# A change to a kernel

A Trainium2 kernel in Tile. Each change is traced through the code before it is run; then its result is given, and at the end why.

## The inputs

From the reference program:

~~~python
kernel_name = 'mk_gps_d2_gnn_r8_40cd40'
~~~

The reference program's inputs, by name, type and shape:

~~~text
x: float32 [1250, 512]
src: int32 [40000]
dst: int32 [40000]
edge_attr_8: float32 [40000, 8]
L0_gnn_Wq: float32 [512, 512]
L0_gnn_bq: float32 [512]
L0_gnn_Wk: float32 [512, 512]
L0_gnn_bk: float32 [512]
L0_gnn_Wv: float32 [512, 512]
L0_gnn_bv: float32 [512]
L0_gnn_Wo: float32 [512, 512]
L0_gnn_bo: float32 [512]
L0_gnn_ln_att_g: float32 [512]
L0_gnn_ln_att_b: float32 [512]
L0_gnn_ln_ff_g: float32 [512]
L0_gnn_ln_ff_b: float32 [512]
L0_gnn_W1: float32 [1024, 512]
L0_gnn_b1: float32 [1024]
L0_gnn_W2: float32 [512, 1024]
L0_gnn_b2: float32 [512]
L0_mix_Wq: float32 [512, 8, 64]
L0_mix_bq: float32 [8, 64]
L0_mix_Wk: float32 [512, 8, 64]
L0_mix_bk: float32 [8, 64]
L0_mix_Wv: float32 [512, 8, 64]
L0_mix_bv: float32 [8, 64]
L0_mix_Wo: float32 [8, 64, 512]
L0_mix_bo: float32 [512]
L0_mix_ln1_scale: float32 [512]
L0_mix_ln1_bias: float32 [512]
L0_mix_W1: float32 [512, 256]
L0_mix_b1: float32 [256]
L0_mix_W2: float32 [256, 512]
L0_mix_b2: float32 [512]
L0_mix_ln2_scale: float32 [512]
L0_mix_ln2_bias: float32 [512]
L0_ffn_ln_g: float32 [512]
L0_ffn_ln_b: float32 [512]
L0_ffn_Wq: float32 [512, 512]
L0_ffn_Wk: float32 [512, 512]
L0_ffn_Wv: float32 [512, 512]
L0_ffn_Wo: float32 [512, 512]
L0_ffn_qn_g: float32 [64]
L0_ffn_kn_g: float32 [64]
L0_ffn_gate_W: float32 [512, 8]
L0_ffn_gate_b: float32 [8]
L0_ffn_W1: float32 [8, 512, 256]
L0_ffn_b1: float32 [8, 256]
L0_ffn_W2: float32 [8, 256, 512]
L0_ffn_b2: float32 [8, 512]
L1_gnn_W_gcn: float32 [512, 512]
L1_gnn_b_gcn: float32 [512]
L1_gnn_W_dense: float32 [512, 512]
L1_gnn_b_dense: float32 [512]
L1_mix_w_qkv: float32 [1536, 512]
L1_mix_w_proj: float32 [512, 512]
L1_mix_b_proj: float32 [512]
L1_mix_w_q: float32 [8, 64]
L1_mix_w_k: float32 [8, 64]
L1_ffn_w_q: float32 [512, 512]
L1_ffn_keys: float32 [8, 256, 2, 32]
L1_ffn_weight_down_embed: float32 [8192, 512]
L1_ffn_weight_up_embed: float32 [8192, 512]
~~~

## The kernel

This version passes the check below. Parts that the changes do not touch are left out, as marked.

~~~python
import math
from contextlib import ExitStack
import numpy as np
import concourse.bass as bass
import concourse.tile as tile
from concourse import mybir
from concourse.masks import make_identity
from concourse._compat import with_exitstack
F32 = mybir.dt.float32
BF16 = mybir.dt.bfloat16
I32 = mybir.dt.int32
U32 = mybir.dt.uint32
AF = mybir.ActivationFunctionType
OP = mybir.AluOpType
AX = mybir.AxisListType
PSUM = bass.MemoryType.PSUM
DRAM = bass.MemoryType.DRAM
SYNC = mybir.DependencyInfo(mybir.DependencyClass.Sync, mybir.DependencyReason.DATA)
P = 128
N = 1250
NP = 1280
NT = NP // P
TAIL = N - (NT - 1) * P
C = 512
KC = C // P
H = 8
D = C // H
E = 40000
EF = E // P
EC = EF + 1
EREM = E - EF * P
B = 3
G = 2 * B
W3 = 3 * (H + 1)
CH = H + 1
NKEY = NP * NP
NB = -(-EC // B)
NROW = NKEY + (G + 1) * P
BIG = 1.0e30
LOWEST = -3.0e38
WSHIFT = 40.0
CHUNKS = ((0, 512), (512, 512), (1024, 256))
GROUPS = ((0, 4), (4, 4), (8, 2))
NEXP = 8
TOPK = 16
NKEYS = 256
# ... lines 47 to 51 left out
):
    COLS[_name] = (sum(n for _, n in COLS.values()), _n)
NCOL = sum(n for _, n in COLS.values())
# ... lines 55 to 58 left out
def tile_gps_layers(ctx: ExitStack, tc: tile.TileContext, a, out):
    nc = tc.nc
    const = ctx.enter_context(tc.tile_pool(name="const", bufs=1))
    s_psum = ctx.enter_context(ExitStack())
    psum = s_psum.enter_context(tc.tile_pool(name="psum", bufs=1, space=PSUM))
    dram = ctx.enter_context(tc.tile_pool(name="dram", bufs=1, space=DRAM))
    def ps_mm(shape=(P, 512), name="mm"):
        return psum.tile(list(shape), F32, tag="mm", bufs=3, name=name)
    def ps_pairs(name):
        return psum.tile([P, B, W3], F32, tag=name, bufs=2 if name == "even" else 1, name=name)
    def ps_tr(shape=(P, 512), name="tr"):
        return psum.tile(list(shape), F32, tag="tr", bufs=2, name=name)
    ident = const.tile([P, P], F32, name="ident")
    make_identity(nc, ident)
# ... lines 73 to 75 left out
    nc.gpsimd.iota(diff, pattern=[[1, P]], base=0, channel_multiplier=-1,
                   allow_small_or_imprecise_dtypes=True)
    tri_t = const.tile([P, P], F32, name="tri_t")
    nc.vector.tensor_scalar(tri_t, diff, 0.0, None, op0=OP.is_ge)
    identb = const.tile([P, P], BF16, name="identb")
    nc.vector.tensor_copy(identb, ident)
    onesb = const.tile([P, P], BF16, name="onesb")
    nc.vector.memset(onesb, 1.0)
    cspread = const.tile([P, 2, P], F32, name="cspread")
    nc.vector.memset(cspread, 0.0)
    for i in range(2):
        for e in range(2):
            r = 64 * i + 32 * e
            nc.vector.memset(cspread[r:r + 1, i, e * D:(e + 1) * D], 1.0)
    cmask = const.tile([P, P], F32, name="cmask")
    nc.vector.tensor_scalar(cmask, diff, 0.0, -BIG, op0=OP.is_gt, op1=OP.mult)
# ... lines 92 to 101 left out
    def load_w(pool, name, kc, n, tag="w", bufs=None, eng=nc.sync):
        t = pool.tile([P, kc, n], F32, tag=tag, name=name, bufs=bufs)
        eng.dma_start(t, a[name].rearrange("(c p) o -> p c o", p=P))
        return t
    def rsqrt(pool, v, shape, eps, name, tag="rs"):
        w = pool.tile(shape, F32, tag=tag + "w", name=name + "w")
        nc.vector.tensor_scalar_add(w, v, eps)
        s = pool.tile(shape, F32, tag=tag + "s", name=name + "s")
        nc.scalar.activation(s, w, AF.Sqrt)
        r = pool.tile(shape, F32, tag=tag + "r", name=name + "r")
        nc.vector.reciprocal(r, s)
        nc.vector.tensor_mul(s, r, r)
        nc.vector.tensor_mul(s, s, w)
        nc.vector.tensor_scalar(s, s, -0.5, 1.5, op0=OP.mult, op1=OP.add)
        nc.vector.tensor_mul(r, r, s)
        return r
    def norm_stats(pool, x_t, eps, name):
        st = pool.tile([P, 6], F32, tag="ln_st", name=name + "st")
        nc.vector.bn_stats(st, x_t)
        mv = pool.tile([P, 2], F32, tag="ln_mv", name=name + "mv")
        nc.vector.bn_aggr(mv, st)
        return mv[:, 0:1], rsqrt(pool, mv[:, 1:2], [P, 1], eps, name)
    def norm(pool, dst, x_t, eps, name):
        m, r = norm_stats(pool, x_t, eps, name)
        nc.vector.tensor_scalar(dst, x_t, m, r, op0=OP.subtract, op1=OP.mult)
    def norm_affine(pool, dst, x_t, eps, g, b, name):
        m, r = norm_stats(pool, x_t, eps, name)
        nc.vector.scalar_tensor_tensor(dst, x_t, m, g, op0=OP.subtract, op1=OP.mult)
        nc.vector.scalar_tensor_tensor(dst, dst, r, b, op0=OP.mult, op1=OP.add)
    def transposed(dst, tiles, t, gain=None, shift=None):
        ps = ps_tr((P, KC, P))
        for c in range(KC):
            nc.tensor.transpose(ps[:, c, :], tiles[:, c * P:(c + 1) * P], ident)
        to = dst[:, :, t * P:(t + 1) * P]
        if gain is None:
            nc.any.tensor_copy(to, ps)
        else:
            for c in range(KC):
                nc.vector.tensor_scalar(to[:, c, :], ps[:, c, :], col(gain, c), col(shift, c),
                                        op0=OP.mult, op1=OP.add)
    def mm(ps, pairs):
        for i, (l, r) in enumerate(pairs):
            nc.tensor.matmul(ps, lhsT=l, rhs=r, start=i == 0, stop=i == len(pairs) - 1)
    def node_mm(ps, xT, t, w, n0=0, n1=C):
        mm(ps, [(xT[:, c, t * P:(t + 1) * P], w[:, c, n0:n1]) for c in range(xT.shape[1])])
    def chan_mm(ps, w, m, xT, c0, cn):
        mm(ps, [(w[:, c, m * P:(m + 1) * P], xT[:, c, c0:c0 + cn]) for c in range(xT.shape[1])])
    adj = dram.tile([NROW, CH], F32, name="adj")
    key_d = dram.tile([EC, P], F32, name="key_d")
    cnt_d = dram.tile([NP, NP], F32, name="cnt_d")
# ... lines 152 to 158 stand in the diff
    s_edge = ctx.enter_context(ExitStack())
    pe = s_edge.enter_context(tc.tile_pool(name="edge", bufs=1, side="right"))
    s_tmp = ctx.enter_context(ExitStack())
    ptmp = s_tmp.enter_context(tc.tile_pool(name="edgetmp", bufs=1, side="right"))
    zrow = pe.tile([P, 1800], F32, name="zrow")
    nc.gpsimd.memset(zrow, 0.0)
    adj_p = adj[0:NKEY, :].rearrange("(p r) c -> p (r c)", p=P)
    step = 16 * 1800
    for z0 in range(0, NKEY * CH // P, step):
        nc.sync.dma_start(adj_p[:, z0:z0 + step].rearrange("p (a f) -> p a f", f=1800),
                            zrow[:, None, :].to_broadcast([P, 16, 1800]))
    nc.sync.dma_start(adj[NKEY:NROW, :].rearrange("(p r) c -> p (r c)", p=P), zrow[:, :(G + 1) * CH])
    def edge_column(name, src, width, dt, fill):
        t = ptmp.tile([P, EC, width] if width > 1 else [P, EC], dt, name=name)
        nc.vector.memset(t[:, EF], fill) if width > 1 else nc.vector.memset(t[:, EF:EC], fill)
        nc.scalar.dma_start(t[:, :EF], src[0:EF * P].rearrange(
            "(p j) k -> p j k" if width > 1 else "(p j) -> p j", j=EF))
        tail = src[EF * P:E]
        nc.scalar.dma_start(t[:EREM, EF] if width > 1 else t[:EREM, EF:EC],
                          tail if width > 1 else tail[:, None])
        return t
    src_i = edge_column("src_i", a["src"], 1, I32, 0)
    dst_i = edge_column("dst_i", a["dst"], 1, I32, 0)
    wgt = edge_column("wgt", a["edge_attr_8"], H, F32, -BIG)
    spare_i = pe.tile([P, G + 1], I32, name="spare_i")
    nc.gpsimd.iota(spare_i, pattern=[[P, G + 1]], base=NKEY, channel_multiplier=1)
# ... lines 185 to 196 stand in the diff
                            spare[:, None, :G].to_broadcast([P, EC // G, G]), op=OP.subtract)
    if whole < EC:
        nc.vector.tensor_tensor(keyrel[:, whole:], key[:, whole:], spare[:, :EC - whole], op=OP.subtract)
    for c0 in range(0, EC, P):
        cn = min(P, EC - c0)
        ps = ps_tr((P, P))
        nc.tensor.transpose(ps[:cn, :], key[:, c0:c0 + cn], ident)
        kt = ptmp.tile([P, P], F32, tag="kt", name="kt", bufs=2)
        nc.vector.tensor_copy(kt[:cn], ps[:cn, :])
        nc.scalar.dma_start(key_d[c0:c0 + cn, :], kt[:cn])
    mx = pe.tile([P, H], F32, name="mx")
    nc.vector.tensor_reduce(mx, wgt.rearrange("p j h -> p h j"), axis=AX.X, op=OP.max)
    ps = ps_tr((P, P))
    nc.tensor.transpose(ps[:H, :], mx, ident)
    mxt = pe.tile([H, 1], F32, name="mxt")
    nc.vector.tensor_reduce(mxt, ps[:H, :], axis=AX.X, op=OP.max)
    ps = ps_tr((P, P))
    nc.tensor.matmul(ps[:, :H], lhsT=mxt[:, 0:1].to_broadcast([H, P]), rhs=ident[:H, :H],
                     start=True, stop=True)
    nc.vector.tensor_scalar(mx, ps[:, :H], -1.0, WSHIFT, op0=OP.mult, op1=OP.add)
    nc.vector.tensor_tensor(wgt, wgt, mx[:, None, :].to_broadcast([P, EC, H]), op=OP.add)
    nc.scalar.activation(wgt, wgt, AF.Exp)
    w3 = pe.tile([P, EC, W3], BF16, name="w3")
    nc.gpsimd.memset(w3, 0.0)
    nc.gpsimd.memset(w3[:, :, H:H + 1], 1.0)
    for i in range(3):
        part = w3[:, :, i * CH:i * CH + H]
        nc.vector.tensor_copy(part, wgt)
        if i < 2:
            nc.vector.tensor_tensor(wgt, wgt, part, op=OP.subtract)
    upto = pe.tile([P, B, P], BF16, name="upto")
    nc.vector.memset(upto, 1.0)
    nc.vector.tensor_scalar(upto[:, B - 1, :], diff, 0.0, None, op0=OP.is_le)
    s_tmp.close()
    pew = s_edge.enter_context(tc.tile_pool(name="edgew", bufs=2, side="right"))
    scattered = []
    def scatter_edges():
        def load_keys(c0):
            cn = min(G + B, EC - c0)
            kr = pew.tile([P, (G + B) * P], F32, name="kr")
            queue = nc.scalar if c0 == 0 else nc.sync
# ... lines 238 to 240 left out
        def add_pairs(acc, eq, n, weights, start):
            for k in range(n):
                nc.tensor.matmul(acc[:, k, :], lhsT=eq[:, k * P:(k + 1) * P], rhs=weights,
                                 start=start and k == 0, stop=True, skip_group_check=True)
        def own(acc, kr, k0, c0, g, cnt, fresh):
            for c in range(g):
                n = (c + 1) * P
                eq = pew.tile([P, B * P], BF16, name="eq", bufs=3)
                nc.vector.scalar_tensor_tensor(
                    eq[:, :n], kr[:, k0 * P:k0 * P + n], key[:, c0 + c:c0 + c + 1],
                    upto[:, B - 1 - c:, :].rearrange("p c x -> p (c x)"), op0=OP.is_equal, op1=OP.mult,
                    accum_out=cnt[:, c:c + 1])
                add_pairs(acc, eq, c + 1, w3[:, c0 + c, :], fresh and c == 0)
        def across(acc, kr, k0, n, c0, g, weights, cnt, fresh):
            for c in range(g):
                eq = pew.tile([P, B * P], BF16, name="eqx", bufs=3)
                nc.vector.tensor_scalar(eq[:, :n * P], kr[:, k0 * P:(k0 + n) * P],
                                        key[:, c0 + c:c0 + c + 1], None, op0=OP.is_equal, op1=OP.add,
                                        accum_out=cnt[:, c:c + 1])
                add_pairs(acc, eq, n, weights(c), fresh and c == 0)
        def scatter(acc, cnt, c0, g, place):
            tot = pew.tile([P, B, CH], F32, name="tot", bufs=NB)
            nc.vector.tensor_reduce(tot[:, :g], acc[:, :g].rearrange("p c (t n) -> p c n t", t=3),
                                    axis=AX.X, op=OP.add)
            row = pew.tile([P, B], F32, name="row")
            nc.vector.scalar_tensor_tensor(row[:, :g], cnt[:, :g], 1.0, keyrel[:, c0:c0 + g],
                                           op0=OP.is_equal, op1=OP.mult)
            idx = pew.tile([P, B], I32, name="idx", bufs=NB)
            nc.vector.tensor_tensor(idx[:, :g], row[:, :g], spare[:, place:place + g], op=OP.add)
            near, cur = (scattered[-1] if scattered else []), []
            for c in range(g):
                st = nc.gpsimd.indirect_dma_start(
                    out=adj, out_offset=bass.IndirectOffsetOnAxis(ap=idx[:, c:c + 1], axis=0),
                    in_=tot[:, c, :], in_offset=None, compute_op=OP.add)
                for x in cur + near:
                    tc.declare_no_dep(st.ins, x.ins, reason="rows of a batch and of the one next to it differ")
                for x in (scattered[-2] if len(scattered) > 1 else []):
                    tc.add_manual_dep(st.ins, x.ins.name, SYNC, reason="rows of batches may agree")
                cur.append(st)
            scattered.append(cur)
        even = None
        for c0 in range(0, EC, G):
            g = min(B, EC - c0)
            o0 = c0 + g
            og = min(B, EC - o0)
            n0 = o0 + og
            ng = min(B, EC - n0)
            kr = load_keys(c0)
            acc = even or ps_pairs("even")
            cnt = pew.tile([P, B], F32, name="cnte")
            own(acc, kr, 0, c0, g, cnt, even is None)
# ... lines 292 to 294 left out
            scatter(acc, cnt, c0, g, 0)
            even = None
            if og:
                odd = ps_pairs("odd")
                own(odd, kr, g, o0, og, cnts[:, 1], True)
                if ng:
                    wx = pew.tile([P, B, W3], BF16, name="wx")
                    nc.vector.scalar_tensor_tensor(
                        wx[:, :og], cnts[:, 0, :og, None].to_broadcast([P, og, W3]), 0.0,
                        w3[:, o0:o0 + og, :], op0=OP.is_equal, op1=OP.mult)
                    even = ps_pairs("even")
                    across(even, kr, g + og, ng, o0, og, lambda c: wx[:, c, :], cnts[:, 2], True)
                cnt = pew.tile([P, B], F32, name="cnto")
                nc.vector.tensor_reduce(cnt[:, :og], cnts[:, :3 if ng else 2, :og].rearrange("p k c -> p c k"),
                                        axis=AX.X, op=OP.add)
                scatter(odd, cnt, o0, og, B)
            yield
    edges = scatter_edges()
    def pump(n):
        for _ in range(n):
            next(edges, None)
    with tc.tile_pool(name="mix", bufs=1) as pm, tc.tile_pool(name="mixw", bufs=2) as pw:
# ... lines 317 to 323 left out
        def row(name):
# ... lines 325 to 344 left out
        va = pm.tile([P, NT, H, D + 1], F32, tag="c", name="va")
        nc.gpsimd.memset(va[:, :, :, D:D + 1], 1.0)
        for t in range(NT):
            ps = ps_mm()
            node_mm(ps, xnT, t, wk)
            nc.vector.tensor_tensor(kp[:, t, :], ps, bke, op=OP.add)
            nc.vector.tensor_scalar_max(kp[:, t, :], kp[:, t, :], eps)
            ps = ps_mm()
            node_mm(ps, xnT, t, wv)
            nc.vector.tensor_tensor(va[:, t, :, :D], ps.rearrange("p (h d) -> p h d", h=H),
                                    row("mix_bv").rearrange("p (h d) -> p h d", h=H), op=OP.add)
            pump(1)
        kv = pm.tile([P, KC, 2, D + 1], F32, name="kv")
        nc.gpsimd.memset(kv, 0.0)
        for j in range(KC):
            ps = ps_mm((P, 2, D + 1), name="kvps")
            for t in range(NT):
                n = TAIL if t == NT - 1 else P
                nc.tensor.matmul(ps, lhsT=kp[:n, t, j * P:(j + 1) * P], rhs=va[:n, t, 2 * j:2 * j + 2, :],
                                 start=t == 0, stop=t == NT - 1)
            nc.any.tensor_copy(kv[:D, j, 0, :], ps[:D, 0, :])
            nc.any.tensor_copy(kv[D:, j, 1, :], ps[D:, 1, :])
            pump(1)
        wq = load_w(pm, "L0_mix_Wq", KC, C, bufs=2)
        qpT = pm.tile([P, KC, NP], F32, tag="c", name="qpT")
        for c0, cn in CHUNKS:
            for m in range(KC):
                ps = ps_mm()
# ... lines 373 to 376 left out
        wo = load_w(pm, "L0_mix_Wo", KC, C, bufs=2)
        w1 = load_w(pm, "L0_mix_W1", KC, 256, bufs=2)
        b2b = rows_bc(pm, a["gnn_rows"][2:3], 1, name="gnn_b2")[:, 0, :]
        nc.vector.tensor_tensor(b2b, row("ln2_b"), b2b, op=OP.add)
        h = pm.tile([P, NT, C], F32, tag="b", name="h")
        hT = pm.tile([P, KC, NP], F32, tag="a", name="hT")
        for t in range(NT):
            tc0 = slice(t * P, (t + 1) * P)
            at = pw.tile([P, H, D], F32, tag="at", name="at")
            rden = pw.tile([P, H], F32, tag="rden", name="rden")
            for i in range(2):
                ps = ps_mm((P, 4, D + 1), name="num")
# ... lines 389 to 391 left out
                nc.vector.reciprocal(rden[:, 4 * i:4 * i + 4], ps[:, :, D])
                nc.vector.tensor_tensor(at[:, 4 * i:4 * i + 4, :], ps[:, :, :D],
                                        rden[:, 4 * i:4 * i + 4, None].to_broadcast([P, 4, D]), op=OP.mult)
            aT = pw.tile([P, KC, P], F32, tag="aT", name="aT")
            transposed(aT, at.rearrange("p h d -> p (h d)"), 0)
            ps = ps_mm()
            node_mm(ps, aT, 0, wo)
            nc.vector.tensor_tensor(h[:, t, :], ps, xn[:, t, :], op=OP.add)
            nc.vector.tensor_tensor(h[:, t, :], h[:, t, :], row("mix_bo"), op=OP.add)
            norm_affine(pw, h[:, t, :], h[:, t, :], 1e-6, row("ln1_s"), row("ln1_b"), "ln1")
            transposed(hT, h[:, t, :], t)
            pump(1)
        w2 = load_w(pm, "L0_mix_W2", 2, C, bufs=2)
        hid = pm.tile([P, 2, NP], F32, tag="c", name="hid")
        for c0, cn in CHUNKS:
            for m in range(2):
                ps = ps_mm()
                chan_mm(ps[:, :cn], w1, m, hT, c0, cn)
                nc.scalar.activation(hid[:, m, c0:c0 + cn], ps[:, :cn], AF.Relu, bias=col("mix_b1", m))
            pump(1)
        for t in range(NT):
            x_t = load_x(t)
            ps = ps_mm()
            node_mm(ps, hid, t, w2)
            f = pw.tile([P, C], F32, tag="f", name="f")
            nc.vector.tensor_tensor(f, ps, h[:, t, :], op=OP.add)
            nc.vector.tensor_tensor(f, f, row("mix_b2"), op=OP.add)
            norm_affine(pw, f, f, 1e-6, row("ln2_s"), b2b, "ln2")
            nc.vector.tensor_tensor(f, f, x_t, op=OP.add)
            nc.sync.dma_start(xm_d[t * P:(t + 1) * P, :], f)
            pump(1)
    def half(e):
        return slice(e * D, (e + 1) * D)
    s_gkv = ctx.enter_context(ExitStack())
    pg = s_gkv.enter_context(tc.tile_pool(name="gkv", bufs=1))
    kT = pg.tile([P, KC, NP], F32, name="kT")
    va = pg.tile([P, NT, C], F32, name="gva")
    with tc.tile_pool(name="gqkv", bufs=2) as pq:
        gbv = rows_bc(pq, a["gnn_rows"][0:2], 2, name="gbv")
        wk = load_w(pq, "gnn_WkT", KC, C, bufs=3)
        wq = load_w(pq, "gnn_WqT", KC, C, bufs=3)
        wv = load_w(pq, "gnn_WvT", KC, C, bufs=3)
        zT = pq.tile([P, KC, NP], F32, name="zT", bufs=1)
        for t in range(NT):
            z = pq.tile([P, C], F32, tag="z", name="z")
            norm(pq, z, xn[:, t, :], 1e-5, "lnz")
            transposed(zT, z, t, "att_g", "att_b")
            xb = pq.tile([P, C], F32, tag="xb", name="xb")
            nc.vector.tensor_tensor(xb, xn[:, t, :], gbv[:, 1, :], op=OP.add)
            nc.scalar.dma_start(xb_d[t * P:(t + 1) * P, :], xb)
        for c0, cn in CHUNKS:
            for m in range(KC):
                ps = ps_mm()
                chan_mm(ps[:, :cn], wk, m, zT, c0, cn)
                nc.vector.tensor_scalar(kT[:, m, c0:c0 + cn], ps[:, :cn], col("gnn_bk", m), None, op0=OP.add)
                ps = ps_mm()
                chan_mm(ps[:, :cn], wq, m, zT, c0, cn)
                qs = pq.tile([P, 512], F32, tag="qs", name="qs", bufs=3)
                nc.scalar.activation(qs[:, :cn], ps[:, :cn], AF.Identity, bias=col("gnn_bq", m))
                nc.sync.dma_start(q_d[:, m, c0:c0 + cn], qs[:, :cn])
                pump(1)
        for t in range(NT):
            ps = ps_mm()
            node_mm(ps, zT, t, wv)
            nc.vector.tensor_tensor(va[:, t, :], ps, gbv[:, 0, :], op=OP.add)
            pump(1)
        pump(EC)
# ... lines 459 to 611 stand in the diff
        return psum.tile(list(shape), F32, tag="acc", bufs=2, name=name)
    pxn = ctx.enter_context(tc.tile_pool(name="xn2", bufs=1))
    X = ctx.enter_context(tc.tile_pool(name="X", bufs=1)).tile([P, NT, C], F32, name="X")
# ... lines 615 to 623 stand in the diff
        for c0, cn in CHUNKS:
            hT = pw.tile([P, 8, 512], F32, tag="hT", name="hT")
            for m in range(8):
                ps = ps_mm()
                chan_mm(ps[:, :cn], w1, m, zT, c0, cn)
                nc.scalar.activation(hT[:, m, :cn], ps[:, :cn], AF.Silu, bias=col("gnn_b1", m))
            for t in range(c0 // P, (c0 + cn) // P):
                xm = pw.tile([P, C], F32, tag="xm", name="xm", bufs=3)
                nc.scalar.dma_start(xm, xm_d[t * P:(t + 1) * P, :])
                ps = ps_mm()
                node_mm(ps, hT, t - c0 // P, w2)
                nc.vector.tensor_tensor(X[:, t, :], ps, X[:, t, :], op=OP.add)
                nc.vector.tensor_tensor(X[:, t, :], X[:, t, :], xm, op=OP.add)
    with tc.tile_pool(name="fy", bufs=1) as py:
        yT = py.tile([P, KC, NP], F32, name="yT")
        s_psum.close()
        with (tc.tile_pool(name="fatt", bufs=1) as pf, tc.tile_pool(name="fattw", bufs=2) as pw,
              tc.tile_pool(name="fpsum", bufs=1, space=PSUM) as psum):
            def ps_pair(name):
                return psum.tile([P, 2, 512], F32, tag="pair", bufs=2, name=name)
            wk = load_w(pf, "L0_ffn_Wk", KC, C, bufs=3)
            wv = load_w(pf, "L0_ffn_Wv", KC, C, bufs=3)
            wq = load_w(pf, "L0_ffn_Wq", KC, C, bufs=3)
            gains = pf.tile([P, 2], F32, name="gains")
            g0 = COLS["qn_g"][0]
            for e in range(2):
                nc.sync.dma_start(gains[e * D:(e + 1) * D, :], a["cols"][:D, g0:g0 + 2])
            nc.vector.tensor_scalar_mul(gains, gains, 8.0)
            hxT = pxn.tile([P, KC, NP], F32, tag="xn", name="hxT")
            qT = pf.tile([P, KC, NP], F32, name="fqT")
            kT = pf.tile([P, KC, NP], F32, name="fkT")
            va = pf.tile([P, NT, C], F32, name="fva")
            sh = pf.tile([P, KC, NP], BF16, name="fsh")
            svs = [pf.tile([P, KC, 2, D], BF16, name=f"fsv{i}") for i in range(2)]
            for sv in svs:
                nc.gpsimd.memset(sv, 0.0)
            def unit_heads(dst, t, w, gain, name):
                ps = psum.tile([P, C], F32, tag="mm", bufs=1, name="mm")
                node_mm(ps, hxT, t, w)
                sq = pw.tile([P, C], F32, tag="sq", name="sq")
                nc.scalar.activation(sq, ps, AF.Square)
                ss = pw.tile([P, H], F32, tag="ss", name="ss")
                nc.vector.tensor_reduce(ss, sq.rearrange("p (h d) -> p h d", h=H), axis=AX.X, op=OP.add)
                r = rsqrt(pw, ss, [P, H], 1e-12, name, tag="l2")
                u = pw.tile([P, H, D], F32, tag="u", name="u")
                nc.vector.tensor_tensor(u, ps.rearrange("p (h d) -> p h d", h=H),
                                        r[:, :, None].to_broadcast([P, H, D]), op=OP.mult)
                pt = ps_pair("ut")
                for m in range(KC):
                    nc.tensor.transpose(pt[:, 0, m * P:(m + 1) * P],
                                        u[:, 2 * m:2 * m + 2, :].rearrange("p h d -> p (h d)"), ident)
                nc.scalar.activation(dst[:, :, t * P:(t + 1) * P],
                                     pt[:, 0, :].rearrange("p (m n) -> p m n", m=KC), AF.Copy, scale=gain)
            for t in range(NT):
                z = pw.tile([P, C], F32, tag="z", name="z")
                norm(pw, z, X[:, t, :], 1e-5, "lna")
                norm(pw, z, z, 1e-5, "lnb")
                pt = ps_pair("hx")
                for c in range(KC):
                    nc.tensor.transpose(pt[:, 0, c * P:(c + 1) * P], z[:, c * P:(c + 1) * P], ident)
                for c in range(KC):
                    nc.vector.tensor_scalar(hxT[:, c, t * P:(t + 1) * P], pt[:, 0, c * P:(c + 1) * P],
                                            col("hx_g", c), col("hx_b", c), op0=OP.mult, op1=OP.add)
                ps = ps_pair("v")
                node_mm(ps[:, 0, :], hxT, t, wv)
                nc.scalar.copy(va[:, t, :], ps[:, 0, :])
                unit_heads(kT, t, wk, gains[:, 1:2], "kn")
                unit_heads(qT, t, wq, gains[:, 0:1], "qn")
            wo = load_w(pf, "L0_ffn_Wo", KC, C, bufs=3)
            def half(e):
                return slice(e * D, (e + 1) * D)
            def find_max(t):
                groups = [(k0, min(512, (t + 1) * P - k0)) for k0 in range(0, (t + 1) * P, 512)]
                ng = len(groups) + 1
                mxc = pw.tile([P, H, ng], F32, tag=f"mxc{ng}", name="mxc")
                for m in range(KC):
                    for i, (k0, kn) in enumerate(groups):
                        st = ps_pair("sc")
                        for e in range(2):
                            nc.tensor.matmul(st[:, e, :kn], lhsT=qT[half(e), m, t * P:(t + 1) * P],
                                             rhs=kT[half(e), m, k0:k0 + kn], start=True, stop=True)
                        last = i == len(groups) - 1
                        n = kn - P if last else kn
                        if n:
                            nc.vector.tensor_reduce(mxc[:, 2 * m:2 * m + 2, i], st[:, :, :n],
                                                    axis=AX.X, op=OP.max)
                        if last:
                            for e in range(2):
                                junk = pw.tile([P, P], BF16, tag="junk", name="junk")
                                for x in ([ng - 1] if n else [i, ng - 1]):
                                    nc.vector.tensor_tensor_reduce(
                                        out=junk, in0=st[:, e, n:kn], in1=cmask, scale=1.0, scalar=LOWEST,
                                        op0=OP.add, op1=OP.max, accum_out=mxc[:, 2 * m + e, x:x + 1])
                mx = pw.tile([P, H], F32, tag="mx", name="mx")
                nc.vector.tensor_reduce(mx, mxc, axis=AX.X, op=OP.max)
                sv = svs[t % 2]
                hi = sv[:, :, :, 0]
                mv = mx.rearrange("p (m e) -> p m e", m=KC)
                nc.vector.tensor_scalar_mul(hi, mv, -1.0)
                nc.vector.scalar_tensor_tensor(sv[:, :, :, 1], mv, -1.0, hi, op0=OP.mult, op1=OP.subtract)
                pt = psum.tile([P, KC, P], BF16, tag="mm", bufs=1, name="shT")
                for m in range(KC):
                    nc.tensor.transpose(pt[:, m, :], sv[:, m].rearrange("p e d -> p (e d)"), identb)
                nc.scalar.copy(sh[:, :, t * P:(t + 1) * P], pt)
            def attend(c0, cn):
                attT = pw.tile([P, KC, 512], F32, tag="attT", name="attT", bufs=1)
                jn = (c0 + cn) // P
                for g in range(2):
                    av = [psum.tile([P, 512], F32, tag="av", bufs=2, name="av") for _ in range(2)]
                    dn = psum.tile([P, 512], F32, tag="dn", bufs=1, name="dn")
                    for j in range(jn):
                        s0 = max(c0, j * P)
                        n = c0 + cn - s0
                        es = []
                        for i in range(2):
                            m = 2 * g + i
                            st = ps_pair("st")
# ... lines 741 to 746 left out
                            ex = pw.tile([P, 2, 512], F32, tag="ex", name="ex", bufs=4)
# ... lines 748 to 753 left out
                        to = slice(s0 - c0, cn)
                        for i in range(2):
                            for e in range(2):
                                hd = 2 * (2 * g + i) + e
# ... lines 758 to 764 left out
                    rd = pw.tile([P, 512], F32, tag="rd", name="rd")
                    nc.vector.reciprocal(rd[:, :cn], dn[:, :cn])
                    for i in range(2):
                        bc = psum.tile([P, 512], F32, tag="mm", bufs=1, name="bc")
                        nc.tensor.matmul(bc[:, :cn], lhsT=cspread[:, i, :], rhs=rd[:, :cn],
                                         start=True, stop=True)
                        bs = pw.tile([P, 512], F32, tag="bs", name="bs")
# ... lines 772 to 781 left out
        psum = s_psum.enter_context(tc.tile_pool(name="psum2", bufs=1, space=PSUM))
        with tc.tile_pool(name="moe", bufs=1) as pf, tc.tile_pool(name="moew", bufs=2) as pw:
# ... lines 784 to 807 left out
            for e in range(NEXP):
# ... lines 809 to 812 left out
                for c0, cn in CHUNKS:
                    hT = pw.tile([P, 2, 512], F32, tag="hT", name="hT", bufs=3)
                    for m in range(2):
                        ps = ps_mm()
                        chan_mm(ps[:, :cn], w1, m, yT, c0, cn)
                        nc.scalar.activation(hT[:, m, :cn], ps[:, :cn], AF.Gelu_apprx_tanh,
                                             bias=col("moe_b1", 2 * e + m))
# ... lines 820 to 824 left out
    with tc.tile_pool(name="l1", bufs=1) as pl, tc.tile_pool(name="l1w", bufs=2) as pw:
# ... lines 826 to 841 left out
        ps = ps_mm()
# ... lines 843 to 921 left out
        ps = ps_tr((P, NT))
# ... lines 923 to 940 left out
    with tc.tile_pool(name="peer", bufs=1) as pl, tc.tile_pool(name="peerw", bufs=2) as pw:
# ... lines 942 to 946 left out
        tiles = {}
# ... lines 948 to 967 left out
        def choose(t):
# ... lines 969 to 971 left out
            for r in range(4):
                for i in range(2):
                    hd = 4 * i + r
# ... lines 975 to 983 left out
            sc = pw.tile([P, H, TOPK, TOPK], F32, tag="sc", name="sc")
# ... lines 985 to 987 left out
        def weigh_experts(t):
            qT, sc = tiles.pop(t)
# ... lines 990 to 994 left out
            ex = pw.tile([P, H, NKEYS], F32, tag="ex", name="ex")
# ... lines 996 to 1001 left out
            den = pw.tile([P, H], F32, tag="den", name="den")
# ... lines 1003 to 1032 left out
def laid_out(i):
# ... lines 1034 to 1037 left out
    def half(x):
        y = np.zeros((P, 1), np.float32)
        y[:D, 0] = x
        return y
# ... lines 1042 to 1091 left out
~~~

## The check

Each version is built for the chip and then run in the instruction-level simulator with its race detector on. The run must end, and the outputs must be finite and agree with the reference within bounds. A version can fail by a data race, a semaphore race, a deadlock, NaN or inf, wrong values, a read of memory that it has not written, or a refusal by the build. The simulator fills memory that was never written with NaN and refuses most reads of bytes that still belong to an earlier tile. Tile gives a tile its slot at its first write; tiles of one tag take their slots in the order in which the code first writes them, while other ready work may be reordered; a deadlock over slots is found when the kernel is built. The race detector takes semaphore waits and drains, with what follows from them, as order. Queue order serves between TensorE's matmuls and transposes, except in the row-tile case below; on another engine it does not order a compute instruction's write after an earlier compute instruction's read, whatever the distance. It also counts as data races, when nothing orders them, two engines on one PSUM bank and 32-partition quadrant, reads included; two matmuls from different row tiles of one tiling mode into one bank and quadrant; and two Pool instructions in which different Q7 cores both read or both write the same 16 partitions, the cores being counted from each operand's start partition. A wait on an engine's compute instruction covers its earlier compute instructions. Most reads of SBUF or PSUM bytes last written under another tensor's name are refused, padding included.

## Change 1, to the kernel above

~~~diff
--- before.py
+++ after.py
@@ -152,7 +152,7 @@
     q_d = dram.tile([P, KC, NP], F32, name="q_d")
     xm_d = dram.tile([NP, C], F32, name="xm_d")
     xb_d = dram.tile([NP, C], F32, name="xb_d")
-    x1_d = dram.tile([NP, C], F32, name="x1_d")
+    att_d = dram.tile([P, KC, NP], F32, name="att_d")
     s_xn = ctx.enter_context(ExitStack())
     pxn = s_xn.enter_context(tc.tile_pool(name="xn", bufs=1, side="right"))
     xn = pxn.tile([P, NT, C], F32, tag="xn", name="xn")
@@ -185,12 +185,12 @@
     spare = pe.tile([P, G + 1], F32, name="spare")
     nc.vector.tensor_copy(spare, spare_i)
     key = pe.tile([P, EC], F32, name="key")
-    srcf = pe.tile([P, EC], F32, name="srcf")
-    nc.vector.tensor_copy(srcf, src_i)
-    nc.vector.tensor_copy(key, dst_i)
-    nc.vector.scalar_tensor_tensor(key, key, float(NP), srcf, op0=OP.mult, op1=OP.add)
+    dstf = pe.tile([P, EC], F32, name="dstf")
+    nc.vector.tensor_copy(dstf, dst_i)
+    nc.vector.tensor_copy(key, src_i)
+    nc.vector.scalar_tensor_tensor(key, key, float(NP), dstf, op0=OP.mult, op1=OP.add)
     nc.vector.tensor_copy(key[EREM:, EF:EC], spare[EREM:, G:G + 1])
-    keyrel = srcf
+    keyrel = dstf
     whole = EC // G * G
     nc.vector.tensor_tensor(keyrel[:, :whole].rearrange("p (s g) -> p s g", g=G),
                             key[:, :whole].rearrange("p (s g) -> p s g", g=G),
@@ -459,153 +459,121 @@
     s_edge.close()
     s_xn.close()
     s_psum.close()
-    SW = 256
-    adj_v = adj[0:NKEY, :].rearrange("(d s) c -> d (s c)", s=NP)
+    adj_v = adj[0:NKEY, :].rearrange("(s d) c -> s (d c)", d=NP)
     with (tc.tile_pool(name="gatt", bufs=1) as pa, tc.tile_pool(name="gattw", bufs=2) as pw,
           tc.tile_pool(name="gpsum", bufs=1, space=PSUM) as psum):
-        def ps_pair(name):
-            return psum.tile([P, 2, 512], F32, tag="pair", bufs=2, name=name)
-        def ps_one(shape=(P, 512), dt=F32, name="one"):
-            return psum.tile(list(shape), dt, tag="one", bufs=1, name=name)
-        wo = load_w(pa, "gnn_WoT", KC, C)
-        svs = [pa.tile([P, KC, 2, D], BF16, name=f"gsv{i}") for i in range(2)]
-        for sv in svs:
-            nc.gpsimd.memset(sv, 0.0)
-        pick = pa.tile([P, 2, 32], F32, name="pick")
-        nc.vector.memset(pick, 0.0)
-        for i in range(2):
-            nc.vector.memset(pick[:, i, i:i + 1], 1.0)
-        pid = pa.tile([P, 1], F32, name="pid")
-        nc.gpsimd.iota(pid, pattern=[[0, 1]], base=0, channel_multiplier=1,
-                       allow_small_or_imprecise_dtypes=True)
-        spread = pa.tile([P, KC, P], F32, name="gspread")
+        spread = pa.tile([H, KC, P], F32, name="gspread")
         for m in range(KC):
             for e in range(2):
+                nc.vector.tensor_copy(spread[:, m, half(e)],
+                                      ident[:H, 2 * m + e:2 * m + e + 1].to_broadcast([H, D]))
+        tiles, scores, weights = {}, {}, {}
+        def load_tile(t):
+            sl = pw.tile([P, NP, CH], F32, tag="slab", name="slab")
+            ld = nc.sync.dma_start(sl.rearrange("p d c -> p (d c)"), adj_v[t * P:(t + 1) * P, :])
+            for x in scattered[-2] + scattered[-1]:
+                tc.add_manual_dep(ld.ins, x.ins.name, SYNC, reason="all edges are in")
+            q = pw.tile([P, KC, P], F32, tag="q", name="q")
+            nc.sync.dma_start(q, q_d[:, :, t * P:(t + 1) * P])
+            tiles[t] = [sl, q]
+        def count(t):
+            cnt = pa.tile([P, NP], F32, name="cnt")
+            nc.scalar.copy(cnt, tiles[t][0][:, :, H])
+            nc.scalar.dma_start(cnt_d[t * P:(t + 1) * P, :], cnt)
+            none = pw.tile([P, NP], BF16, tag="none", name="none")
+            nc.vector.tensor_scalar(none, cnt, 0.0, -BIG, op0=OP.is_equal, op1=OP.mult)
+            den = pw.tile([P, H], F32, tag="den", name="den")
+            tiles[t] += [none, den]
+        def score(t, m):
+            q = tiles[t][1]
+            sc = psum.tile([P, 2 * NP], F32, tag="sc", name="sc")
+            mms = []
+            for e, d0, dn in ((0, 1024, 256), (1, 256, 512), (0, 0, 512), (1, 768, 512), (0, 512, 512), (1, 0, 256)):
+                mm_ = nc.tensor.matmul(sc[:, e * NP + d0:e * NP + d0 + dn], lhsT=q[half(e), m, :],
+                                       rhs=kT[half(e), m, d0:d0 + dn], start=True, stop=True, skip_group_check=True)
+                mms.append(mm_.ins)
+            tc.add_manual_dep(mms[5], mms[0].name, SYNC, reason="row tiles of one bank")
+            scores[t, m] = sc
+        def exponentials(t, m):
+            none, sc, exs = tiles[t][2], scores.pop((t, m)), []
+            low = pw.tile([P, 2], F32, tag="low", name="low")
+            for e in range(2):
+                ex = pw.tile([P, NP], F32, tag="ex", name="ex", bufs=4)
+                nc.vector.tensor_tensor_reduce(
+                    out=ex, in0=sc[:, e * NP:(e + 1) * NP], in1=none, scale=-0.125, scalar=-LOWEST,
+                    op0=OP.add, op1=OP.min, accum_out=low[:, e:e + 1])
+                exs.append(ex)
+            nc.vector.scalar_tensor_tensor(low, low, 0.01 * BIG, low, op0=OP.is_lt, op1=OP.mult)
+            for e in range(2):
+                nc.scalar.activation(exs[e], exs[e], AF.Exp, bias=low[:, e:e + 1], scale=-1.0)
+            scores[t, m] = exs
+        def weigh(t, m):
+            sl, den = tiles[t][0], tiles[t][3]
+            exs = scores.pop((t, m))
+            for e in range(2):
                 hd = 2 * m + e
-                nc.vector.tensor_scalar(spread[:, m, half(e)], pid.to_broadcast([P, D]),
-                                        float(32 * (hd % 4) + hd // 4), None, op0=OP.is_equal)
-        def load_slabs(s0):
-            slabs = []
+                nc.vector.scalar_tensor_tensor(exs[e], exs[e], 1.0, sl[:, :, hd], op0=OP.mult, op1=OP.mult,
+                                               accum_out=den[:, hd:hd + 1])
+            weights[t, m] = exs
+        def turn(t, m):
+            turned = []
+            for ex in weights.pop((t, m)):
+                wT = pw.tile([P, NT, P], F32, tag="wT", name="wT", bufs=4)
+                for d0, dn in GROUPS:
+                    ps = psum.tile([P, 4, P], F32, tag="tr", bufs=2, name="tr")
+                    for k in range(dn):
+                        nc.tensor.transpose(ps[:, k, :], ex[:, (d0 + k) * P:(d0 + k + 1) * P], ident)
+                    nc.scalar.copy(wT[:, d0:d0 + dn, :], ps[:, :dn])
+                turned.append(wT)
+            weights[t, m] = turned
+        def values(t, m):
+            if m == 0:
+                tiles[t].append(psum.tile([P, KC, P], F32, tag="av", name="av"))
+            av, turned = tiles[t][4], weights.pop((t, m))
             for d in range(NT):
-                sl = pw.tile([P, SW, CH], F32, tag="slab", name="slab", bufs=11)
-                ld = nc.sync.dma_start(sl.rearrange("p s c -> p (s c)"),
-                                       adj_v[d * P:(d + 1) * P, s0 * CH:(s0 + SW) * CH])
-                for x in scattered[-2] + scattered[-1]:
-                    tc.add_manual_dep(ld.ins, x.ins.name, SYNC, reason="all edges are in")
-                slabs.append(sl)
-            return slabs
-        def find_max(s0, slabs):
-            q = pw.tile([P, KC, SW], F32, tag="q", name="q")
-            nc.scalar.dma_start(q, q_d[:, :, s0:s0 + SW])
-            sh = pw.tile([P, KC, SW], BF16, tag="sh", name="sh")
-            for i in range(SW // P):
-                t = s0 // P + i
-                mine = slice(i * P, (i + 1) * P)
-                cnt = pa.tile([P, NP], F32, name="cnt")
-                none = pw.tile([P, NP], BF16, tag="none", name="none")
-                mxc = pw.tile([P, H, len(CHUNKS)], F32, tag="mxc", name="mxc")
-                for g, (d0, dn) in enumerate(GROUPS):
-                    ps = ps_one((P, 4, P), name="cntps")
-                    for k in range(dn):
-                        nc.tensor.transpose(ps[:, k, :], slabs[d0 + k][:, mine, H], ident)
-                    to = slice(d0 * P, (d0 + dn) * P)
-                    nc.scalar.copy(cnt[:, to], ps.rearrange("p d x -> p (d x)")[:, :dn * P])
-                    nc.vector.tensor_scalar(none[:, to], cnt[:, to], 0.0, -BIG, op0=OP.is_equal, op1=OP.mult)
-                    for m in range(KC):
-                        st = ps_pair("sc")
-                        for e in range(2):
-                            nc.tensor.matmul(st[:, e, :dn * P], lhsT=q[half(e), m, mine],
-                                             rhs=kT[half(e), m, to], start=True, stop=True)
-                        for e in range(2):
-                            junk = pw.tile([P, 512], BF16, tag="junk", name="junk")
-                            nc.vector.tensor_tensor_reduce(
-                                out=junk[:, :dn * P], in0=st[:, e, :dn * P], in1=none[:, to], scale=1.0,
-                                scalar=LOWEST, op0=OP.add, op1=OP.max,
-                                accum_out=mxc[:, 2 * m + e, g:g + 1])
-                nc.scalar.dma_start(cnt_d[t * P:(t + 1) * P, :], cnt)
-                mx = pw.tile([P, H], F32, tag="mx", name="mx")
-                nc.vector.tensor_reduce(mx, mxc, axis=AX.X, op=OP.max)
-                nc.vector.scalar_tensor_tensor(mx, mx, -0.1 * BIG, mx, op0=OP.is_gt, op1=OP.mult)
-                sv = svs[i]
-                hi = sv[:, :, :, 0]
-                mv = mx.rearrange("p (m e) -> p m e", m=KC)
-                nc.vector.tensor_scalar_mul(hi, mv, -1.0)
-                nc.vector.scalar_tensor_tensor(sv[:, :, :, 1], mv, -1.0, hi, op0=OP.mult, op1=OP.subtract)
-                pt = ps_one((P, KC, P), BF16, "shT")
-                for m in range(KC):
-                    nc.tensor.transpose(pt[:, m, :], sv[:, m].rearrange("p e d -> p (e d)"), identb)
-                nc.scalar.copy(sh[:, :, mine], pt)
-            return q, sh
-        def attend(s0, slabs, q, sh):
-            avs = [psum.tile([P, 2, SW], F32, tag="av", bufs=2, name="av") for _ in range(2)]
-            dn = psum.tile([P, SW], F32, tag="dn", bufs=1, name="dn")
-            for d in range(0, NT, 2):
-                for g in range(2):
-                    exs = []
-                    for i in range(2):
-                        m = 2 * g + i
-                        st = ps_pair("st")
-                        for e in range(2):
-                            nc.tensor.matmul(st[:, e, :], lhsT=onesb[half(e), :],
-                                             rhs=sh[half(e), m, None, :].to_broadcast([D, 2, SW]),
-                                             start=True, stop=False, skip_group_check=True)
-                        for k in range(2):
-                            for e in range(2):
-                                nc.tensor.matmul(st[:, e, k * SW:(k + 1) * SW],
-                                                 lhsT=kT[half(e), m, (d + k) * P:(d + k + 1) * P],
-                                                 rhs=q[half(e), m, :], start=False, stop=k == 1,
-                                                 skip_group_check=True)
-                        ex = pw.tile([P, 2, SW, 2], F32, tag="ex", name="ex", bufs=3)
-                        nc.scalar.activation(ex.rearrange("p k s e -> p e (k s)"), st, AF.Exp, scale=0.125)
-                        for k in range(2):
-                            nc.vector.scalar_tensor_tensor(ex[:, k], ex[:, k], 2.0,
-                                                           slabs[d + k][:, :, 2 * m:2 * m + 2],
-                                                           op0=OP.min, op1=OP.mult)
-                        exs.append(ex)
-                    for i in range(2):
-                        for k in range(2):
-                            for e in range(2):
-                                hd = 2 * (2 * g + i) + e
-                                nc.tensor.matmul(avs[g][half(e), i, :],
-                                                 lhsT=va[:, d + k, hd * D:(hd + 1) * D], rhs=exs[i][:, k, :, e],
-                                                 start=d + k == 0 and i == 0, stop=d + k == NT - 1,
-                                                 skip_group_check=True)
-                    for k in range(2):
-                        for i in range(2):
-                            for e in range(2):
-                                r = 64 * i + 32 * e
-                                nc.tensor.matmul(dn[r:r + 32, :], lhsT=pick[:, g, :], rhs=exs[i][:, k, :, e],
-                                                 start=d + k == 0 and g == 0,
-                                                 stop=d + k == NT - 1 and g == 1, skip_group_check=True)
-            rd = pw.tile([P, SW], F32, tag="rd", name="rd")
-            nc.scalar.copy(rd, dn)
-            nc.vector.scalar_tensor_tensor(rd, rd, 0.0, rd, op0=OP.is_equal, op1=OP.add)
-            nc.vector.reciprocal(rd, rd)
-            attT = pa.tile([P, KC, SW], F32, name="attT")
+                for e in range(2):
+                    hd = 2 * m + e
+                    nc.tensor.matmul(av[half(e), m, :], lhsT=va[:, d, hd * D:(hd + 1) * D], rhs=turned[e][:, d, :],
+                                     start=m == 0 and d == 0, stop=d == NT - 1, skip_group_check=True)
+        def finish(t):
+            den, av = tiles.pop(t)[3:]
+            nc.vector.scalar_tensor_tensor(den, den, 0.0, den, op0=OP.is_equal, op1=OP.add)
+            nc.vector.reciprocal(den, den)
+            ps = psum.tile([P, 4, P], F32, tag="tr", bufs=2, name="tr")
+            nc.tensor.transpose(ps[:H, 0, :], den, ident)
+            rd = pw.tile([H, P], F32, tag="rd", name="rd")
+            nc.scalar.copy(rd, ps[:H, 0, :])
+            ps = psum.tile([P, KC, P], F32, tag="tr", bufs=2, name="tr")
             for m in range(KC):
-                bc = ps_one(name="bc")
-                nc.tensor.matmul(bc[:, :SW], lhsT=spread[:, m, :], rhs=rd, start=True, stop=True)
-                bs = pw.tile([P, SW], F32, tag="bs", name="bs")
-                nc.scalar.copy(bs, bc[:, :SW])
-                nc.vector.tensor_tensor(attT[:, m, :], avs[m // 2][:, m % 2, :], bs, op=OP.mult)
-            for i in range(SW // P):
-                t = s0 // P + i
-                x1 = pw.tile([P, C], F32, tag="x1", name="x1")
-                nc.scalar.dma_start(x1, xb_d[t * P:(t + 1) * P, :])
-                ps = ps_one()
-                node_mm(ps, attT, i, wo)
-                nc.vector.tensor_tensor(x1, ps, x1, op=OP.add)
-                nc.sync.dma_start(x1_d[t * P:(t + 1) * P, :], x1)
-        slabs = load_slabs(0)
-        qsh = find_max(0, slabs)
-        for s0 in range(0, NP, SW):
-            nxt = s0 + SW < NP
-            now, nqsh = slabs, qsh
-            if nxt:
-                slabs = load_slabs(s0 + SW)
-            attend(s0, now, *nqsh)
-            if nxt:
-                qsh = find_max(s0 + SW, slabs)
+                nc.tensor.matmul(ps[:, m, :], lhsT=spread[:, m, :], rhs=rd, start=m == 0, stop=True,
+                                 skip_group_check=True)
+            bs = pa.tile([P, KC, P], F32, name="bs")
+            nc.scalar.copy(bs, ps)
+            attT = pw.tile([P, KC, P], F32, tag="attT", name="attT")
+            nc.vector.tensor_tensor(attT, av, bs, op=OP.mult)
+            nc.scalar.dma_start(att_d[:, :, t * P:(t + 1) * P], attT)
+        load_tile(0)
+        steps = [(t, m) for t in range(NT) for m in range(KC)]
+        n = len(steps)
+        score(*steps[0])
+        for i in range(n + 2):
+            if i < n:
+                t, m = steps[i]
+                if m == 0:
+                    if t + 1 < NT:
+                        load_tile(t + 1)
+                    count(t)
+                exponentials(t, m)
+            if i > 1:
+                turn(*steps[i - 2])
+            if i + 1 < n:
+                score(*steps[i + 1])
+            if i > 1:
+                values(*steps[i - 2])
+                if steps[i - 2][1] == KC - 1:
+                    finish(steps[i - 2][0])
+            if 0 < i <= n:
+                weigh(*steps[i - 1])
     s_gkv.close()
     psum = s_psum.enter_context(tc.tile_pool(name="psum2", bufs=1, space=PSUM))
     def ps_acc(shape=(P, 512), name="acc"):
@@ -615,9 +583,16 @@
     with tc.tile_pool(name="gff", bufs=1) as pf, tc.tile_pool(name="gffw", bufs=2) as pw:
         w1 = load_w(pf, "gnn_W1T", KC, 1024, tag="w1")
         w2 = load_w(pf, "gnn_W2T", 8, C, tag="w2")
+        wo = load_w(pf, "gnn_WoT", KC, C)
         zT = pf.tile([P, KC, NP], F32, name="zT2")
         for t in range(NT):
-            nc.sync.dma_start(X[:, t, :], x1_d[t * P:(t + 1) * P, :])
+            attT = pw.tile([P, KC, P], F32, tag="attT", name="attT")
+            nc.sync.dma_start(attT, att_d[:, :, t * P:(t + 1) * P])
+            xb = pw.tile([P, C], F32, tag="xb", name="xb")
+            nc.scalar.dma_start(xb, xb_d[t * P:(t + 1) * P, :])
+            ps = ps_mm()
+            node_mm(ps, attT, 0, wo)
+            nc.vector.tensor_tensor(X[:, t, :], ps, xb, op=OP.add)
             z = pw.tile([P, C], F32, tag="z", name="z")
             norm(pw, z, X[:, t, :], 1e-5, "lnf")
             transposed(zT, z, t, "ff_g", "ff_b")
~~~

### Trace

1. The diff, hunk by hunk.
- Hunk 1: DRAM `x1_d` becomes `att_d` [128, 4, 1280].
- Hunk 2: `key` = src·1280 + dst instead of dst·1280 + src; `keyrel` aliases `dstf`.
- Hunk 3: `adj_v` is viewed by source row. New `spread` [8, 4, 128]. SBUF tags `slab`, `q`, `none`, `den`, `low`, `ex` (4), `wT` (4), `rd`, `attT`. PSUM tags `sc`, `tr` (2), `av`. One manual dependency in `score`, and a pipelined loop over 40 steps.
- Hunk 4: the `wo` projection moves into `gff`, reading `att_d` and `xb_d`.

2. Hunk 2. Edge keys stay below 1250·1280 < 2^24, so they are exact in fp32. Row `src·NP + dst` matches `"(s d) c -> s (d c)"`. `keyrel` overwrites `dstf` after its single read, as tracked tile accesses. `cnt_d` rows were source nodes before (transposed slabs) and are source nodes now (`tiles[t][0][:, :, H]`). The layouts agree.

3. PSUM space. `sc` is 2560 fp32 = 10240 B = 5 banks; `tr` is 2 × 2 KiB; `av` is 512 fp32 = 1 bank. 5 + 2 + 1 = 8 of 8. Every tile is a whole number of banks, so `sc` starts on a bank boundary.

4. SBUF space per partition, in bytes.
- `slab` 1280·9·4 = 46080 × 2 = 92160
- `q` 4096, `none` 5120, `ex` 20480, `wT` 20480, `rd` 1024, `attT` 4096, `den` and `low` about 128
- `spread` 2048, `cnt` 5120, `bs` 2048
- `kT` + `va` 40960

The sum is about 197760 (193 KiB). The old version held `slab` 101376, `q` 8192, `sh` 4096, `none` 5120, `junk` 2048, `ex` 12288, `rd`/`bs` 4096, `x1` 4096, `wo` 8192, `svs` 2048, `spread` 2048, `cnt` 5120, `attT` 4096, plus 40960: about 204000. The new phase is smaller than one that fitted. In `gff`, 8 + 4 + 4 KiB is added after `gkv` has closed.

5. Banks of the six matmuls in `score`; column = e·1280 + d0. e=0 reads partitions 0–63 (row tile 0), e=1 reads partitions 64–127 (row tile 64).
- mm0: e0, 1024–1280, bank 2
- mm1: e1, 1536–2048, bank 3
- mm2: e0, 0–512, bank 0
- mm3: e1, 2048–2560, bank 4
- mm4: e0, 512–1024, bank 1
- mm5: e1, 1280–1536, bank 2

No output crosses a bank. Coverage is 0–1280 for both heads. Only bank 2 is shared by two row tiles, which the Trainium skill page "PSUM — Partial Sum Buffer" says software must synchronise. `tc.add_manual_dep(mms[5], mms[0].name, SYNC, ...)` has the waiter first, the same argument order as `add_manual_dep(ld.ins, x.ins.name, ...)`, so mm5 waits for mm0. By the same page, mm5's `start=True` clears bits and leaves mm0's data; nothing accumulates there afterwards.

6. Across steps: is mm0 of step i+1 ordered after mm5 of step i in bank 2? `sc` has one slot. Its release follows both `tensor_tensor_reduce` reads, and these wait on the matmuls. The chain runs through semaphores. `sc` is read by VectorE only.

7. The 8-row matmuls in `finish`. `lhsT=spread[:, m, :]` and `rd` both start at partition 0, so all four share one row tile; their `tr` slot comes through a release by its earlier ScalarE reader. `start=m == 0` clears the bank, and m=1..3 overwrite disjoint columns with clear bits. All of `ps` is written before `nc.scalar.copy(bs, ps)`. `ps[:H, 0, :]` is read exactly as written. `spread` is fully written: 4 × 2 halves from `ident[:H]`.

8. `values`. All matmuls have K=128; the outputs are column tiles at partitions 0 and 64. At m=0, d=0, e=0 clears quadrants 0–1 and e=1 clears quadrants 2–3. For m=1..3, d=0 finds its columns clear and overwrites, and later d accumulate. No second start lands on an open group. `tiles[t]` is [sl, q, none, den, av], so index 4 and `[3:]` are right.

9. Slots, run by hand.
- `ex` (4): i=0 takes two and i=1 takes two. At i=2, `exponentials` needs step 0's pair, last read by `turn(0)`, which is written later in the same trip. `turn(0)` needs `weigh(0)` (trip 1), `tr` and `wT`; none depends on `exponentials(2)`. Tile may move that ready work ahead, so no cycle forms.
- `sc`: `score(i+1)` waits on `exponentials(i)`, which waits on `turn(i-2)`, a TensorE predecessor.
- `slab` (2): at i=4, `load_tile(2)` needs slab 0, last read by `weigh(0,3)` at the end of trip 4. That needs `exponentials(3)` only. `count(1)` reads slab 1, already loaded.
- `q` (2): q0 is last read by `score(0,3)` in trip 2.
- `den` (2): den1 is first written in trip 5, den0 is freed by `finish(0)` in trip 5, den2 is first written in trip 9.
- `av` (1): `finish(0)` in trip 5 precedes `values(1,0)` in trip 6.
- Last trips: i=36 skips the load, i=40 runs `weigh(39)`, i=41 runs `turn(39)`, `values`, `finish(9)`.

No wait closes on itself.

10. Values. `ex` = −0.125·(s + none); non-edges give 1.25e29, which is finite. `low` = −0.125·max over edges, seeded with 3e38; this assumes the accumulation reduces the scaled output, which the passing code with `scale=1.0` does not show and on which the Trainium skill does not say. Rows without edges give 1.25e29 ≥ 1e28, so `low` becomes 0. Exp(−ex + low) is ≤ 1 on edges and 0 elsewhere. `den` sums ex·weight, with `accum_out` used as in `own`; zero becomes 1 before the reciprocal. The denominator for channel partition p is head 2m + p//64, matching `av`.

11. Same-engine neighbours. The `low` write, its in-place update and the ScalarE bias read are tracked tile accesses. Each VectorE instruction has at most one PSUM input, and SBUF inputs start at partition 0. The removed slab-load dependencies reappear in `load_tile`. The slab row is 11520 elements, a contiguous run per partition.

12. Hunk 4. `att_d` is written for all ten t before it is read, and `xb_d` is written in `gqkv`. `node_mm(ps, attT, 0, wo)` matches the old `node_mm(ps, attT, i, wo)`. Tags `w`, `attT`, `xb` are new in these pools.

13. Weighing. No certain fault was found. The riskiest new access is mm5 into bank 2 from row tile 64, closed by the `"row tiles of one bank"` dependency. The remaining doubts are the slot order of `ex` and the scaled reduce. The forecast is a pass.

Verdict before the run: it passes the check (chance of passing: 66 in 100).

### Result

The version failed with a data race.

~~~text
PsumBankConflict: PSUM bank conflict (core 0): PE WRITE(sc_6917) and the earlier PE WRITE(sc_6917) both use PSUM bank 2, partitions 0-31, and nothing orders them: the earlier instruction is PE instruction #3704 and engine PE is only synchronized with PE instructions through #3703. PSUM collision: two Tensor Engine matmuls from different row tiles (stationary operands at SBUF partitions 0 and 64, tiling mode 64x128) write the same PSUM bank quadrant (partitions 0-127 and 0-127) without ordering. The PE array runs different row tiles of one tiling mode concurrently; on trn2 this is NRT error 1004 (PSUM_COLLISION) at 4 or more fp32 columns per matmul and silently wrong sums at 1-2 columns.
Prior Instruction I-6918 :  PE Matmult wait:S[DVE_49]>=1668 out=[dt.float32@sc_6917_set+1024:[[2560, 128], [1, 256]]] in=[dt.float32@kT_5607_set+1024:[[5120, 64], [1, 256]], dt.float32@q_6915_set:[[512, 64], [1, 128]]] start_tensor_calc=True stop_tensor_calc=True tile_size=(64, 128) tile_position=(0, 0) 
Current Instruction I-6923 :  PE Matmult out=[dt.float32@sc_6917_set+1280:[[2560, 128], [1, 256]]] in=[dt.float32@kT_5607_set+327680:[[5120, 64], [1, 256]], dt.float32@q_6915_set+32768:[[512, 64], [1, 128]]] start_tensor_calc=True stop_tensor_calc=True tile_size=(64, 128) tile_position=(64, 0)  update:S[PE_49]+=6
~~~

## Trying a fix

Both matmuls belong to one `score` call. I-6918 writes `sc_6917` columns 1024–1279 from tile position (0, 0); I-6923 writes 1280–1535 from (64, 0). Both spans fill bank 2, columns 1024–1535. Step 5 saw the shared bank but took `add_manual_dep` for a wait. I-6923 prints no wait and I-6918 no semaphore update: between TensorE instructions Tile leaves queue order, which does not order row tiles. The fault is set off by `sc = psum.tile([P, 2 * NP], ...)`, whose heads meet inside a bank. A repair must keep row tiles out of one bank. Three whole banks per head do so, also across steps; at 6 banks, plus `av`, one is left for `tr`. No other printed tile of this phase mixes row tiles of one mode.

~~~diff
--- before.py
+++ after.py
@@ -487,11 +487,9 @@
         def score(t, m):
             q = tiles[t][1]
-            sc = psum.tile([P, 2 * NP], F32, tag="sc", name="sc")
-            mms = []
-            for e, d0, dn in ((0, 1024, 256), (1, 256, 512), (0, 0, 512), (1, 768, 512), (0, 512, 512), (1, 0, 256)):
-                mm_ = nc.tensor.matmul(sc[:, e * NP + d0:e * NP + d0 + dn], lhsT=q[half(e), m, :],
-                                       rhs=kT[half(e), m, d0:d0 + dn], start=True, stop=True, skip_group_check=True)
-                mms.append(mm_.ins)
-            tc.add_manual_dep(mms[5], mms[0].name, SYNC, reason="row tiles of one bank")
+            sc = psum.tile([P, 2, 1536], F32, tag="sc", name="sc")
+            for d0, dn in CHUNKS:
+                for e in range(2):
+                    nc.tensor.matmul(sc[:, e, d0:d0 + dn], lhsT=q[half(e), m, :],
+                                     rhs=kT[half(e), m, d0:d0 + dn], start=True, stop=True)
             scores[t, m] = sc
         def exponentials(t, m):
@@ -501,5 +499,5 @@
                 ex = pw.tile([P, NP], F32, tag="ex", name="ex", bufs=4)
                 nc.vector.tensor_tensor_reduce(
-                    out=ex, in0=sc[:, e * NP:(e + 1) * NP], in1=none, scale=-0.125, scalar=-LOWEST,
+                    out=ex, in0=sc[:, e, :NP], in1=none, scale=-0.125, scalar=-LOWEST,
                     op0=OP.add, op1=OP.min, accum_out=low[:, e:e + 1])
                 exs.append(ex)
@@ -521,5 +519,5 @@
                 wT = pw.tile([P, NT, P], F32, tag="wT", name="wT", bufs=4)
                 for d0, dn in GROUPS:
-                    ps = psum.tile([P, 4, P], F32, tag="tr", bufs=2, name="tr")
+                    ps = psum.tile([P, 4, P], F32, tag="tr", bufs=1, name="tr")
                     for k in range(dn):
                         nc.tensor.transpose(ps[:, k, :], ex[:, (d0 + k) * P:(d0 + k + 1) * P], ident)
@@ -540,9 +538,9 @@
             nc.vector.scalar_tensor_tensor(den, den, 0.0, den, op0=OP.is_equal, op1=OP.add)
             nc.vector.reciprocal(den, den)
-            ps = psum.tile([P, 4, P], F32, tag="tr", bufs=2, name="tr")
+            ps = psum.tile([P, 4, P], F32, tag="tr", bufs=1, name="tr")
             nc.tensor.transpose(ps[:H, 0, :], den, ident)
             rd = pw.tile([H, P], F32, tag="rd", name="rd")
             nc.scalar.copy(rd, ps[:H, 0, :])
-            ps = psum.tile([P, KC, P], F32, tag="tr", bufs=2, name="tr")
+            ps = psum.tile([P, KC, P], F32, tag="tr", bufs=1, name="tr")
             for m in range(KC):
                 nc.tensor.matmul(ps[:, m, :], lhsT=spread[:, m, :], rhs=rd, start=m == 0, stop=True,
~~~

Head 0 now owns banks 0–2 of `sc` and head 1 banks 3–5, so the two row tiles never meet, within a step or across steps. PSUM comes to 6 + 1 + 1 = 8 of 8 banks. With one `tr` slot each group waits for its ScalarE copy; `rd` is copied out before the `spread` matmuls need the slot, so no cycle forms. What remains open is the scaled reduce, which the race may have hidden. A pass is likely. Chance of passing: 80 in 100.

The patched version passed the check.

The run confirms that the two heads of `score` no longer share a bank; the patched version was not run on a chip. This cures the fault and adds no ordering edge between the two heads' matmuls. It gives up the second `tr` slot, so a group's transposes now wait for the copy of the one before. "A repair must keep row tiles out of one bank" is too strong: a real semaphore wait between the two matmuls would also serve.

## Why change 1 failed

The rule comes from the check and from the Trainium skill, "PSUM — Partial Sum Buffer": matmuls from different row tiles of one tiling mode may not write one bank and quadrant unsynchronised, and disjoint columns do not help. Before the change, `st[:, e, ...]` of a `[P, 2, 512]` tile gave each head a bank of its own.

On a chip such a collision is error 1004. Four matmuls stand between this pair, and whether the two writes still overlap is not run.

The trace in hindsight. Step 5 computed the banks correctly and found the pair, then closed it with "so mm5 waits for mm0". It checked only the argument order against `add_manual_dep(ld.ins, x.ins.name, ...)`, where both ends are DMAs on different queues.

The printed code showed both ends in `score` as `nc.tensor.matmul` into one tile. The original kernel's printed matmuls with `lhsT` and `rhs` sliced by `half(e)` relied on no manual edge. Step 13 repeated the error by calling the access closed.

The bank and byte sums of steps 3 and 4 recount correctly. The two doubts of step 13, `ex` with `bufs=4` and `scale=-0.125`, stand unchanged in the patched version, which passed.

To carry over. When matmuls from different row tiles of one tiling mode write one PSUM tile, compute the bank and quadrants of each output. Do not count a manual dependency between two TensorE matmuls as a semaphore wait; separate banks per row tile close the case.
